# Graph network layers: edge attention, neighbour averaging, edge MLP with maximum

A Trainium2 kernel in raw Bass, and a series of changes to it. Each change is traced through the code, then its result is given.

The kernel runs as stages, each a block in which the engines have their own instruction streams and are ordered only by explicit semaphore waits and increments. Early stages build node tables, slot lists and count matrices in DRAM; later ones compute edge attention, propagate sums over nodes, and judge edges with a two-layer network and a running maximum. `judge_edges` walks 782 chunks of up to 512 edges with two buffer halves `u`. SP loads attributes, injected rows and flags, GpSimd gathers source rows through `ring`, PE transposes and multiplies, the vector engine scans in `hold` and `top`, and ACT copies, rectifies and stores. Each half has its own semaphores, and the targets on them grow by a fixed amount per step.

## The inputs

The reference program's inputs, by name, type and shape:

~~~text
x: float32 [12500, 32]
src: int32 [400000]
dst: int32 [400000]
edge_attr_32: float32 [400000, 32]
L0_gnn_w1_W: float32 [32, 32]
L0_gnn_w1_b: float32 [32]
L0_gnn_w2_W: float32 [32, 32]
L0_gnn_w2_b: float32 [32]
L0_gnn_a: float32 [1, 32]
L2_gnn_W1: float32 [96, 64]
L2_gnn_b1: float32 [64]
L2_gnn_W2: float32 [64, 32]
L2_gnn_b2: float32 [32]
~~~

## The kernel

This version passes the check below. Parts that the changes do not touch are left out, as marked.

~~~python
import concourse.bass as bass
from concourse import mybir
from contextlib import ExitStack
P = 128
N_NODES, N_EDGES, FEAT, HID = 12500, 400000, 32, 64
NH = -(-N_NODES // P)
N_PAD = NH * P
TILES = N_EDGES // P
SUB = 32
BLOCK = 512
N_BLOCKS = -(-(TILES + N_NODES - 1) // BLOCK)
SLOTS = N_BLOCKS * BLOCK
SLOT_COLS = SLOTS // P
N_SUBS = SLOTS // SUB
HI_PART = 14
N_PARTS = NH // HI_PART
MATRIX_PARTS = (slice(0, 4), slice(4, N_PARTS))
CHUNK = 512
LANES = CHUNK // P
GROUPS = 4
CHUNKS = -(-N_EDGES // CHUNK)
GROUP_CHUNKS = -(-CHUNKS // GROUPS)
GROUP_EDGES = GROUP_CHUNKS * CHUNK
E_PAD = GROUPS * GROUP_EDGES
SLOT_BATCH = 31
N_BATCHES = SLOT_COLS // SLOT_BATCH
INFO_SPARE = 13056
NEG = -1.0e30
EPS = 1e-5
Y0_ROW = FEAT + 2
f32, bf16, i32 = mybir.dt.float32, mybir.dt.bfloat16, mybir.dt.int32
ALU = mybir.AluOpType
ACT = mybir.ActivationFunctionType
AX = mybir.AxisListType
class Names:
    pass
def rows_of(ap):
    return bass.IndirectOffsetOnAxis(ap=ap, axis=0)
def over_features(ap):
    return ap.unsqueeze(2).to_broadcast([P, NH, FEAT])
def prepare_constants(nc, sb, sem, pb, D, S):
    zeros = sb("zeros", [P, 7168], f32)
    ones_i = sb("ones_i", [P, 1], i32)
    theta = sb("theta", [P, 25], i32)
    theta_t = sb("theta_t", [P, 25], i32)
    tile_head_cols = -(-(TILES - 1) // P)
    src_pad = sb("src_pad", [P, LANES], i32)
    dst_run = TILES
    dst_sb = sb("dst_sb", [P, dst_run + 1], i32)
    keep = sb("keep", [P, dst_run], bf16)
    neg = sb("neg", [P, dst_run], bf16)
# ... lines 52 to 67 left out
    with nc.Block() as block:
        @block.sync
        def _(sp):
            heads = D.dst[:].rearrange("(t e) -> t e", e=P)[1:TILES, 0:1]
            full = (tile_head_cols - 1) * P
            sp.dma_start(theta[:, 0:tile_head_cols - 1],
                         heads[0:full].rearrange("(r p) o -> p (r o)", p=P),
                         allow_slow_non_contiguous=True).then_inc(heads_loaded, 16)
            sp.dma_start(theta[0:TILES - 1 - full, tile_head_cols - 1:tile_head_cols],
                         heads[full:TILES - 1],
                         allow_slow_non_contiguous=True).then_inc(heads_loaded, 16)
            sp.dma_start(D.edge_table[:, 0:P], D.src[:].rearrange("(t e) -> t e", e=P)).then_inc(table_copied, 16)
            sp.dma_start(D.edge_table[:, P:2 * P], D.dst[:].rearrange("(t e) -> t e", e=P)).then_inc(table_copied, 16)
            runs = D.dst[:].rearrange("(p i) -> p i", p=P)
            sp.wait_ge(dst_edge, 1)
            sp.dma_start(dst_sb[:, 1:dst_run + 1], runs).then_inc(dst_loaded, 16)
            sp.dma_start(dst_sb[1:P, 0:1], runs[0:P - 1, dst_run - 1:dst_run],
                         allow_slow_non_contiguous=True).then_inc(dst_loaded, 16)
            sp.wait_ge(src_zero, 1)
            whole = N_EDGES // CHUNK
            sp.dma_start(S.src_all[:, 0:whole * LANES].rearrange("p (k j) -> p k j", j=LANES),
                         D.src[0:whole * CHUNK].rearrange("(k p j) -> p k j", p=P, j=LANES)).then_inc(src_loaded, 16)
            rest = (N_EDGES - whole * CHUNK) // LANES
            sp.dma_start(S.src_all[0:rest, whole * LANES:(whole + 1) * LANES],
                         D.src[whole * CHUNK:N_EDGES].rearrange("(p j) -> p j", j=LANES)).then_inc(src_loaded, 16)
            sp.wait_ge(keep_made, 1)
            sp.dma_start(D.keep[0:N_EDGES].rearrange("(p i) -> p i", p=P), keep[:]).then_inc(flags_stored, 16)
            sp.wait_ge(neg_made, 1)
            sp.dma_start(D.neg[0:N_EDGES].rearrange("(p i) -> p i", p=P), neg[:]).then_inc(flags_stored, 16)
            pad = (E_PAD - N_EDGES) // P
            sp.dma_start(D.keep[N_EDGES:E_PAD].rearrange("(p i) -> p i", p=P), zero_bf[:, 0:pad]).then_inc(flags_stored, 16)
            sp.dma_start(D.neg[N_EDGES:E_PAD].rearrange("(p i) -> p i", p=P), zero_bf[:, 0:pad]).then_inc(flags_stored, 16)
            sp.wait_ge(table_copied, 32)
            sp.wait_ge(src_loaded, 32)
            sp.wait_ge(flags_stored, 64)
        @block.scalar
        def _(act):
            act.wait_ge(zeroed, 1)
            act.dma_start(D.slot_flags[:].rearrange("(p i) o -> p (i o)", p=P),
                          zeros[:, 0:(SLOTS + P) // P].bitcast(i32)).then_inc(flags_zero, 16)
            per = P * 7168 // FEAT
            for r in range(E_PAD // per):
                act.dma_start(D.inject[r * per:(r + 1) * per, :].rearrange("(p i) f -> p (i f)", p=P),
                              zeros[:]).then_inc(inject_zero, 16)
            act.wait_ge(inject_zero, 16 * (E_PAD // per))
        @block.gpsimd
        def _(pool):
# ... lines 115 to 147 left out
            for r in range(tile_head_cols):
                n = P if r < full else last
                pg.indirect_dma_start(out=D.slot_flags[:], out_offset=rows_of(theta[0:n, r:r + 1]),
                                      in_=ones_i[0:n, :], in_offset=None).then_inc(flags_set, 16)
            pool.wait_ge(flags_set, 16 * tile_head_cols)
        @block.vector
        def _(dve):
            nc.vector.memset(zeros[:], 0.0)
            nc.vector.memset(zero_bf[:], 0.0).then_inc(zeroed, 1)
            nc.vector.memset(dst_sb[:, 0:1], -1).then_inc(dst_edge, 1)
            nc.vector.memset(S.src_all[:], 0).then_inc(src_zero, 1)
            dve.wait_ge(dst_loaded, 32)
            nc.vector.tensor_tensor(keep[:], dst_sb[:, 1:dst_run + 1], dst_sb[:, 0:dst_run],
                                    ALU.is_equal).then_inc(keep_made, 1)
            dve.wait_ge(keep_made, 1)
            nc.vector.tensor_scalar(neg[:], keep[:], 1.0, -NEG, ALU.subtract, ALU.mult).then_inc(neg_made, 1)
            dve.wait_ge(made, 2)
            nc.vector.tensor_copy(S.ident_bf[:], S.ident[:])
def prepare_nodes(nc, sb, sem, pb, D, S):
    STEP = 7
# ... lines 168 to 190 left out
    with nc.Block() as block:
        @block.sync
        def _(sp):
            sp.wait_ge(pad_zero, 1)
            sp.dma_start(S.x[:, 0:full, :], D.x[0:full * P, :].rearrange("(h p) f -> p h f", p=P)).then_inc(x_loaded, 16)
            sp.dma_start(S.x[0:N_NODES - full * P, full, :], D.x[full * P:N_NODES, :]).then_inc(x_loaded, 16)
            sp.dma_start(w_nat[:, 0, :], D.w2_W[:, :]).then_inc(w_loaded, 16)
            sp.dma_start(w_nat[:, 1, :], D.w1_W[:, :]).then_inc(w_loaded, 16)
            sp.dma_start(a_col[:], D.a[:, :].rearrange("o k -> k o"), allow_slow_non_contiguous=True).then_inc(w_loaded, 16)
            sp.dma_start(w_all[FEAT:FEAT + 1, 0, :], D.w2_b[:].unsqueeze(0)).then_inc(w_loaded, 16)
            sp.dma_start(w_all[FEAT:FEAT + 1, 2, :], D.w1_b[:].unsqueeze(0)).then_inc(w_loaded, 16)
            sp.wait_ge(emptied, 4 * (NH // STEP))
            sp.dma_start(D.table0[:, :].rearrange("(h p) f -> p h f", p=P), table[:]).then_inc(stored, 16)
            sp.wait_ge(stored, 16)
        @block.vector
        def _(dve):
            nc.vector.memset(S.x[:, full, :], 0.0).then_inc(pad_zero, 1)
            nc.vector.memset(xt[FEAT:FEAT + 1, :], 1.0)
            nc.vector.memset(w_all[FEAT:FEAT + 1, 1, :], 0.0)
            dve.wait_ge(w_loaded, 80)
            nc.vector.tensor_scalar(a_neg[:], a_col[:].to_broadcast([FEAT, FEAT]), -1.0, None, ALU.mult).then_inc(a_made, 1)
            dve.wait_ge(w_turned, 1)
            nc.vector.tensor_copy(w_all[0:FEAT], p_w[:]).then_inc(w_made, 1)
            dve.wait_ge(x_loaded, 32)
            with dve.Fori(0, NH // STEP) as i:
                dve.wait_ge(x_turned, i)
                nc.vector.tensor_copy(x_step[:], S.x[:, bass.ds(i * STEP, STEP), :]).then_inc(x_staged, 1)
                dve.wait_ge(x_turned, i + 1)
                dve.wait_ge(multiplied, i)
                nc.vector.tensor_copy(xt[0:FEAT, :], p_xt[:, 0:STEP * P]).then_inc(xt_made, 1)
                dve.wait_ge(multiplied, i + 1)
                for bank, n in ((0, 4), (1, 3)):
                    lin = p_lin[:, bank, 0:n * 96].rearrange("p (j c) -> p j c", c=96)
                    at = bass.ds(i * STEP + 4 * bank, n)
                    nc.vector.tensor_copy(table[:, at, :], lin[:, :, 0:2 * FEAT]).then_inc(emptied, 1)
                    nc.vector.tensor_tensor(S.base[:, at, :], x_step[:, 4 * bank:4 * bank + n, :],
                                            lin[:, :, 2 * FEAT:3 * FEAT], ALU.add).then_inc(emptied, 1)
                dve.wait_ge(emptied, 4 * i + 4)
        @block.tensor
        def _(pe):
            pe.wait_ge(w_loaded, 80)
            pe.wait_ge(a_made, 1)
            nc.tensor.transpose(p_w[:, 0, :], w_nat[:, 0, :], S.ident[0:FEAT, 0:FEAT])
# ... lines 234 to 249 left out
def prepare_slots(nc, sb, sem, pb, D, S):
    C, B = SLOT_COLS, SLOT_BATCH
# ... lines 252 to 377 left out
        def _(act):
            with act.Fori(0, N_BATCHES) as i:
                for n, key in enumerate((S.key_hi, S.key_lo)):
                    act.wait_ge(keys_turned, 2 * i + n + 1)
                    nc.scalar.copy(key[:, bass.ds(i * B * P, B * P)],
                                   p_keys[:].rearrange("p b e -> p (b e)")[:, 0:B * P]).then_inc(keys_kept, 1)
        @block.sync
        def _(sp):
            slot_rows = D.slot_flags[:].rearrange("v o -> (v o)")
            sp.dma_start(flags[:, 0, :], slot_rows[0:SLOTS].rearrange("(c p) -> c p", p=P)).then_inc(flags_loaded, 16)
            sp.dma_start(flags[:, 1, :], slot_rows[1:SLOTS + 1].rearrange("(c p) -> c p", p=P)).then_inc(flags_loaded, 16)
            sp.wait_ge(row_made, 1)
            sp.dma_start(D.info[0:1, :], first_row[:]).then_inc(row_stored, 16)
            sp.wait_ge(row_stored, 16)
        @block.gpsimd
        def _(pool):
            with pool.Fori(1, N_BATCHES + 1) as batch:
                pool.wait_ge(flags_loaded, 32)
                pool.wait_ge(ring_ready, batch)
                for j in range(B):
                    nc.gpsimd.indirect_dma_start(out=edges[:, j, :], out_offset=None, in_=D.edge_table[:, :],
                                                 in_offset=rows_of(idx_ring[:, j:j + 1])).then_inc(gathered, 16)
            with pool.Fori(1, N_BATCHES + 1) as batch:
                pool.wait_ge(flags_loaded, 32)
                pool.wait_ge(scat_ready, batch)
                for j in range(B):
                    nc.gpsimd.indirect_dma_start(out=D.info[:, :], out_offset=rows_of(idx_ring[:, j:j + 1]),
                                                 in_=info_ring[:, j, :], in_offset=None).then_inc(scattered, 16)
            pool.wait_ge(scattered, 16 * C)
# ... lines 407 to 424 left out
        def _(sp):
            with nc.allow_non_contiguous_dma(reason="one row of two numbers per node, once"):
                sp.dma_start(own[:], D.info[1:1 + N_PAD, :].rearrange("(h p) c -> p h c", p=P)).then_inc(loaded, 16)
                sp.dma_start(prev[:], D.info[0:N_PAD, :].rearrange("(h p) c -> p h c", p=P)).then_inc(loaded, 16)
# ... lines 429 to 451 left out
        def _(act):
            act.wait_ge(v, S.root_at)
            nc.scalar.activation(end[:], tmp[:], ACT.Sqrt).then_inc(rooted, 1)
def build_matrix(nc, sb, sem, pb, D, S):
    QUARTERS, SLOTS_Q = 4, SUB // 4
# ... lines 457 to 472 left out
        def _(act):
            pair_keys(0, 0)
            with act.Fori(0, N_SUBS // 2) as i:
                for u in range(2):
                    s = i * 2 + u
                    act.wait_ge(hot, s * 2)
                    pair_keys(s * SUB + SUB, 1 - u)
                    act.wait_ge(stored[u], i * 32)
                    for r in range(QUARTERS):
                        act.wait_ge(counted[u], i * QUARTERS + (r + 1))
                        nc.scalar.copy(
                            stage[:, u, :, r * SLOTS_Q:(r + 1) * SLOTS_Q].rearrange("p h (b v) -> p h b v", b=2),
                            counts[:, r % 2, :, 0:4 * NH].rearrange("p b (v h) -> p h b v", h=NH)).then_inc(staged[r % 2], 1)
        @block.vector
        def _(dve):
            with dve.Fori(0, N_SUBS // 2) as i:
                for u in range(2):
                    dve.wait_ge(paired, i * 4 + (2 * u + 2))
                    dve.wait_ge(counted[u], i * QUARTERS)
                    for out, ramp, two, n in ((hot_hi, S.ramp_hi, key2_hi, NH), (hot_lo, S.ramp_lo, key2_lo, P)):
                        nc.vector.tensor_tensor(
                            out[:, u].rearrange("p v (h t) -> p v h t", t=2),
                            ramp[:].rearrange("p (h t) -> p h t", t=2).unsqueeze(1).to_broadcast([P, SUB, n // 2, 2]),
                            two[:, u].unsqueeze(2).to_broadcast([P, SUB, n // 2, 2]), ALU.is_equal).then_inc(hot, 1)
        @block.tensor
        def _(pe):
            with pe.Fori(0, N_SUBS // 2) as i:
                for u in range(2):
                    pe.wait_ge(hot, i * 4 + (2 * u + 2))
                    for r in range(QUARTERS):
                        pe.wait_ge(staged[r % 2], i * 4 + (2 * u + r // 2))
                        for n in range(SLOTS_Q):
                            slot = r * SLOTS_Q + n
                            last = nc.tensor.matmul(counts[:, r % 2, n // 4, NH * (n % 4):NH * (n % 4) + NH],
                                                    hot_lo[:, u, slot, :], hot_hi[:, u, slot, :],
                                                    start=True, stop=True)
                        last.then_inc(counted[u], 1)
        @block.sync
        def _(sp):
            with sp.Fori(0, N_SUBS // 2) as i:
                for u in range(2):
                    for half in range(2):
                        sp.wait_ge(staged[half], i * 4 + (2 * u + 2))
                    for rows, parts in zip(D.matrix, MATRIX_PARTS):
                        sp.dma_start(rows[bass.ds(i * 2 + u, 1), :, :, :].rearrange("s q p x -> p (s q) x"),
                                     stage[:, u].rearrange("p (q h) v -> p q (h v)", q=N_PARTS)[:, parts]).then_inc(stored[u], 16)
            for u in range(2):
                sp.wait_ge(stored[u], 32 * (N_SUBS // 2))
def attend_edges(nc, sb, sem, pb, D, S):
    EACH = GROUPS * LANES
# ... lines 523 to 552 left out
    V = 3
    STEPS = GROUP_CHUNKS
    with nc.Block() as block:
        @block.gpsimd
        def _(pool):
            with pool.Fori(0, STEPS // 2) as i:
                for u in range(2):
                    pool.wait_ge(first_listed, 2)
                    pool.wait_ge(packed[u], i)
                    pool.wait_ge(listed[u], i)
                    for g in range(GROUPS):
                        for j in range(LANES):
                            nc.gpsimd.indirect_dma_start(out=rows[:, u, g, j, :], out_offset=None, in_=D.table0[:, :],
                                                         in_offset=rows_of(ring[:, u, g, j:j + 1])).then_inc(gathered[u], 16)
        @block.tensor
        def _(pe):
            with pe.Fori(0, STEPS // 2) as i:
                for u in range(2):
                    c = i * 2 + u
                    pe.wait_ge(used[1 - u], i + u)
                    pe.wait_ge(packed[u], i + 1)
                    for j in range(LANES):
                        for p_out, w in ((p_val, 0), (p_score, 1)):
                            last = nc.tensor.transpose(p_out[:, j::LANES], pack[:, u, j, w].rearrange("p g f -> p (g f)"), S.ident[:])
                    last.then_inc(turned[u], 1)
                    pe.wait_ge(emptied, c * 2)
                    pe.wait_ge(scanned, c * 2 + 2)
                    for j in range(LANES):
                        nc.tensor.transpose(p_num[:, j, :], num[:, u, j::LANES], S.ident[:])
                    for j in range(LANES):
                        nc.tensor.matmul(p_stat[:, 0, j, :], den[:, u, j::LANES], S.group_pick[:], start=True, stop=True)
                        last = nc.tensor.matmul(p_stat[:, 1, j, :], peak[:, u, 1 + j::LANES], S.group_pick[:], start=True, stop=True)
                    last.then_inc(back[u], 1)
# ... lines 586 to 639 left out
        def _(sp):
            with sp.Fori(0, STEPS // 2) as i:
                for u in range(2):
                    c = i * 2 + u
                    sp.wait_ge(used[u], i)
                    for g in range(GROUPS):
                        first = c * CHUNK + g * GROUP_EDGES
                        sp.dma_start(neg[FEAT * g:FEAT * (g + 1), u],
                                     D.neg[bass.ds(first, CHUNK)].unsqueeze(0).to_broadcast([FEAT, CHUNK])).then_inc(flagged[u], 16)
                    sp.wait_ge(emptied, c * 2 + 2)
                    for g in range(GROUPS):
                        first = c * CHUNK + g * GROUP_EDGES
                        sp.dma_start(D.scan0[bass.ds(first, CHUNK), :].rearrange("(p j) w -> p (j w)", j=LANES),
                                     out[:, u, g].rearrange("p j w -> p (j w)")).then_inc(stored[u], 16)
            for u in range(2):
                sp.wait_ge(stored[u], 16 * GROUPS * (STEPS // 2))
# ... lines 656 to 665 left out
def finish_attention(nc, sb, sem, pb, D, S):
# ... lines 667 to 687 left out
    with nc.Block() as block:
        @block.sync
        def _(sp):
            for g in range(GROUPS - 1):
                e = (g + 1) * GROUP_EDGES - 1
                sp.dma_start(cut[:, g, :], D.scan0[e:e + 1, :].to_broadcast([P, Y0_ROW])).then_inc(cuts, 16)
                sp.dma_start(cut_dst[:, g, :], D.dst[e:e + 2].unsqueeze(0).to_broadcast([P, 2])).then_inc(cuts, 16)
        @block.gpsimd
        def _(pool):
            for h in range(NH):
                nc.gpsimd.indirect_dma_start(out=last[:, h, :], out_offset=None, in_=D.scan0[:, :],
                                             in_offset=rows_of(S.last_edge[:, h:h + 1])).then_inc(gathered, 16)
        @block.vector
        def _(dve):
            dve.wait_ge(cuts, 32 * (GROUPS - 1))
            link(nc.vector.tensor_copy(cut_dst_f[:], cut_dst[:]))
            dve.wait_ge(gathered, 16 * NH)
            link(nc.vector.tensor_copy(top[:], last[:, :, FEAT + 1]))
            for g in range(GROUPS - 1):
# ... lines 707 to 729 left out
        def _(act):
            act.wait_ge(v, at["side"])
            nc.scalar.activation(side[:], side[:], ACT.Exp).then_inc(weighed, 1)
            act.wait_ge(root_go, 1)
            nc.scalar.activation(S.stat[:, 1], S.stat[:, 1], ACT.Sqrt).then_inc(root_done, 1)
def propagate(nc, sb, sem, pb, D, S, name, turn, before, after):
    ROUNDS = 3
    SUBS = BLOCK // SUB
# ... lines 738 to 753 left out
    V = 6
# ... lines 755 to 758 left out
    with nc.Block() as block:
        @block.sync
        def _(sp):
            with sp.Fori(first, first + ROUNDS) as k:
                with sp.Fori(0, N_BLOCKS) as b:
                    for q in range(N_PARTS):
                        sp.wait_ge(used[q], k * N_BLOCKS + b)
                        rows = D.matrix[0] if q < MATRIX_PARTS[0].stop else D.matrix[1]
                        sp.dma_start(part[:, q], rows[bass.ds(b * SUBS, SUBS), q % MATRIX_PARTS[0].stop, :, :]
                                     .rearrange("s p x -> p s x")).then_inc(loaded[q], 16)
        @block.scalar
        def _(act):
            with act.Fori(first, first + ROUNDS) as k:
                with act.Fori(0, N_BLOCKS) as b:
                    n = k * N_BLOCKS + b
                    act.wait_ge(scanned, n)
                    act.dma_start(keep[:], D.slot_flags[bass.ds(b * BLOCK, BLOCK), :].rearrange("v o -> o v")
                                  .to_broadcast([3 * FEAT, BLOCK])).then_inc(flagged, 16)
                    act.wait_ge(stored, n * 16)
                    act.wait_ge(back, n + 1)
                    nc.scalar.copy(out[:], p_out[:]).then_inc(emptied, 1)
                    act.wait_ge(emptied, n + 1)
                    act.dma_start(D.slot_sums[bass.ds(b * BLOCK, BLOCK), :].rearrange("(p j) f -> p (j f)", j=LANES),
                                  out[:].rearrange("p j f -> p (j f)")).then_inc(stored, 16)
            act.wait_ge(root_go, 1)
            nc.scalar.activation(S.stat[:, 1], S.stat[:, 1], ACT.Sqrt).then_inc(root_done, 1)
        @block.tensor
        def _(pe):
            with pe.Fori(first, first + ROUNDS) as k:
                with pe.Fori(0, N_BLOCKS) as b:
# ... lines 789 to 791 left out
                    for q in range(N_PARTS):
                        pe.wait_ge(loaded[q], n * 16 + 16)
                        here = part[:, q].rearrange("p s (h v) -> p s h v", v=SUB)
                        for m in range(HI_PART):
# ... lines 796 to 798 left out
                            if m == HI_PART - 1:
                                last.then_inc(used[q], 1)
                    pe.wait_ge(emptied, n)
                    pe.wait_ge(scanned, n + 1)
                    for j in range(LANES):
# ... lines 804 to 806 left out
        def _(dve):
# ... lines 808 to 811 left out
            with dve.Fori(first, first + ROUNDS) as k:
                def step(ins, nth):
                    ins.then_inc(v, 1)
                    dve.wait_ge(v, k * V + (base + nth - first * V))
# ... lines 816 to 820 left out
                with dve.Fori(0, N_BLOCKS) as b:
                    n = k * N_BLOCKS + b
                    dve.wait_ge(flagged, n * 16 + 16)
                    dve.wait_ge(carried, n)
                    dve.wait_ge(back, n)
# ... lines 826 to 829 left out
                    nc.vector.tensor_copy(carry[:], slot_sum[:, BLOCK - 1:]).then_inc(carried, 1)
                dve.wait_ge(gathered, (k + 1) * 16 * NH)
                dve.wait_ge(splitted, k + 1)
                step(nc.vector.tensor_tensor(sums[:], sums[:], over_features(after[:]), ALU.mult), 5)
# ... lines 834 to 838 left out
        def _(pool):
            with pool.Fori((first + 1) * 16 * N_BLOCKS, (first + ROUNDS + 1) * 16 * N_BLOCKS, 16 * N_BLOCKS) as blocks_stored:
                pool.wait_ge(S.tables_done, 1)
                pool.wait_ge(stored, blocks_stored)
                for h in range(NH):
                    nc.gpsimd.indirect_dma_start(out=sums[:, h, :], out_offset=None, in_=D.slot_sums[:, :],
                                                 in_offset=rows_of(S.last_slot[:, h:h + 1])).then_inc(gathered, 16)
def spread_nodes(nc, sb, sem, pb, D, S):
    stored = sem("spread_table_stored")
    placed = sem("spread_rows_placed")
    with nc.Block() as block:
        @block.sync
        def _(sp):
            sp.dma_start(D.table2[:, :].rearrange("(h p) f -> p h f", p=P), S.x[:]).then_inc(stored, 16)
            sp.wait_ge(stored, 16)
        @block.gpsimd
        def _(pool):
            for h in range(NH):
                nc.gpsimd.indirect_dma_start(out=D.inject[:, :], out_offset=rows_of(S.first_edge[:, h:h + 1]),
                                             in_=S.x[:, h, :], in_offset=None).then_inc(placed, 16)
            pool.wait_ge(placed, 16 * NH)
def judge_edges(nc, sb, sem, pb, D, S):
    WIDE = 3 * FEAT
# ... lines 862 to 868 left out
    w1 = sb("w1_2", [WIDE, HID], f32)
    w2 = sb("w2_2", [HID, P], f32)
    b1 = sb("b1_2", [HID, 1], f32)
    p_feat = pb("p_feat", [WIDE, 2, CHUNK], f32)
    p_hid = pb("p_hid", [HID, CHUNK], f32)
    p_msg = pb("p_msg", [P, 2, CHUNK], f32)
    p_back = pb("p_back", [P, LANES, FEAT], f32)
    def pair_of(what):
        return [sem(f"judge_{what}_{u}") for u in range(2)]
    begun = sem("judge_first_states_made")
    w_loaded = sem("judge_weights_loaded")
    first_listed = sem("judge_first_sources_listed")
    listed, gathered, loaded, turned = pair_of("sources_listed"), pair_of("rows_gathered"), pair_of("rows_loaded"), pair_of("rows_turned")
    copied, held, lifted, rectified = pair_of("features_copied"), pair_of("dst_held"), pair_of("hidden_multiplied"), pair_of("hidden_rectified")
    sent, topped, back = pair_of("messages_multiplied"), pair_of("maxima_scanned"), pair_of("maxima_turned_back")
    emptied, stored = pair_of("out_emptied"), pair_of("out_stored")
    STEPS = CHUNKS
    assert STEPS % 2 == 0
    last_edges = N_EDGES - (STEPS - 1) * CHUNK
    def skewed(eng, stage):
        with eng.Fori(0, STEPS // 2 - 1) as i:
            stage(i * 2 + 1, 1, i)
            stage(i * 2 + 2, 0, i + 1)
        stage(STEPS - 1, 1, STEPS // 2 - 1)
    def before(u, n):
        return (0, n) if u else (1, n - 1)
    with nc.Block() as block:
        @block.gpsimd
        def _(pool):
            with pool.Fori(0, STEPS // 2) as i:
                for u in range(2):
                    pool.wait_ge(first_listed, 2)
                    pool.wait_ge(turned[u], i)
                    pool.wait_ge(listed[u], i)
                    for j in range(LANES):
                        nc.gpsimd.indirect_dma_start(out=rows[:, u, j, 0:FEAT], out_offset=None, in_=D.table2[:, :],
                                                     in_offset=rows_of(ring[:, u, j:j + 1])).then_inc(gathered[u], 16)
        @block.sync
        def _(sp):
            sp.wait_ge(begun, 1)
            sp.dma_start(w1[0:FEAT, :], D.W1[0:FEAT, :]).then_inc(w_loaded, 16)
            sp.dma_start(w1[FEAT:2 * FEAT, :], D.W1[2 * FEAT:3 * FEAT, :]).then_inc(w_loaded, 16)
            sp.dma_start(w1[2 * FEAT:3 * FEAT, :], D.W1[FEAT:2 * FEAT, :]).then_inc(w_loaded, 16)
            sp.dma_start(w2[:, 0:FEAT], D.W2[:, :]).then_inc(w_loaded, 16)
            sp.dma_start(b1[:], D.b1[:].unsqueeze(1), allow_slow_non_contiguous=True).then_inc(w_loaded, 16)
            def load(k, u, n):
                at = bass.ds(k * CHUNK, CHUNK)
                sp.dma_start(rows[0:n // LANES, u, :, FEAT:2 * FEAT],
                             D.attr[bass.ds(k * CHUNK, n), :].rearrange("(p j) f -> p j f", j=LANES)).then_inc(loaded[u], 16)
                sp.dma_start(rows[:, u, :, 2 * FEAT:WIDE],
                             D.inject[at, :].rearrange("(p j) f -> p j f", j=LANES)).then_inc(loaded[u], 16)
                sp.dma_start(flags[0:FEAT, u], D.neg[at].unsqueeze(0).to_broadcast([FEAT, CHUNK])).then_inc(loaded[u], 16)
                sp.dma_start(flags[2 * FEAT:WIDE, u], D.keep[at].unsqueeze(0).to_broadcast([FEAT, CHUNK])).then_inc(loaded[u], 16)
            with sp.Fori(0, STEPS // 2 - 1) as i:
                for u in range(2):
                    sp.wait_ge(turned[u], i)
                    sp.wait_ge(topped[u], i)
                    load(i * 2 + u, u, CHUNK)
            for u in range(2):
                sp.wait_ge(turned[u], STEPS // 2 - 1)
                sp.wait_ge(topped[u], STEPS // 2 - 1)
                load(STEPS - 2 + u, u, last_edges if u else CHUNK)
        @block.tensor
        def _(pe):
            def turn(u, n):
                pe.wait_ge(copied[u], n)
                pe.wait_ge(held[u], n)
                pe.wait_ge(loaded[u], n * 64 + 64)
                pe.wait_ge(gathered[u], n * (16 * LANES) + 16 * LANES)
                for j in range(LANES):
                    last = nc.tensor.transpose(p_feat[:, u, j::LANES], rows[:, u, j, :], S.ident[:])
                last.then_inc(turned[u], 1)
            def lift(u, n):
                pe.wait_ge(rectified[1 - u], n if u == 0 else n + 1)
                pe.wait_ge(copied[u], n + 1)
                pe.wait_ge(held[u], n + 1)
                nc.tensor.matmul(p_hid[:], w1[:], feat[:, u], start=True, stop=True).then_inc(lifted[u], 1)
            def send(u, n):
                pe.wait_ge(topped[u], n)
                pe.wait_ge(rectified[u], n + 1)
                nc.tensor.matmul(p_msg[:, u], w2[:], hidden[:, u], start=True, stop=True).then_inc(sent[u], 1)
            def turn_back(u, n):
                pe.wait_ge(emptied[1 - u], n if u == 0 else n + 1)
                pe.wait_ge(topped[u], n + 1)
                for j in range(LANES):
                    last = nc.tensor.matmul(p_back[:, j, :], best[:, u, j::LANES], S.ident[0:FEAT, 0:FEAT], start=True, stop=True)
                last.then_inc(back[u], 1)
            def stage(k, u, n):
                turn(u, n)
                send(*before(u, n))
                lift(u, n)
                turn_back(*before(u, n))
            pe.wait_ge(w_loaded, 80)
            turn(0, 0)
            lift(0, 0)
            skewed(pe, stage)
            send(1, STEPS // 2 - 1)
            turn_back(1, STEPS // 2 - 1)
        @block.vector
        def _(dve):
            nc.vector.memset(rows[:, 1, :, FEAT:2 * FEAT], 0.0)
            nc.vector.memset(w2[:], 0.0)
            nc.vector.memset(feat[2 * FEAT:WIDE, 1, CHUNK - 1:], 0.0)
            nc.vector.memset(best[:, 1, CHUNK - 1:], NEG).then_inc(begun, 1)
            dve.wait_ge(begun, 1)
            def hold(u, n):
                dve.wait_ge(lifted[u], n)
                dve.wait_ge(held[1 - u], n if u == 0 else n + 1)
                dve.wait_ge(loaded[u], n * 64 + 64)
                dve.wait_ge(turned[u], n + 1)
                nc.vector.tensor_tensor_scan(out=feat[2 * FEAT:WIDE, u], data0=flags[2 * FEAT:WIDE, u],
                                             data1=p_feat[2 * FEAT:WIDE, u],
                                             initial=feat[2 * FEAT:WIDE, 1 - u, CHUNK - 1:],
                                             op0=ALU.mult, op1=ALU.add).then_inc(held[u], 1)
            def top(u, n):
                dve.wait_ge(back[u], n)
                dve.wait_ge(topped[1 - u], n if u == 0 else n + 1)
                dve.wait_ge(sent[u], n + 1)
                nc.vector.tensor_tensor_scan(out=best[:, u], data0=flags[0:FEAT, u], data1=p_msg[0:FEAT, u],
                                             initial=best[:, 1 - u, CHUNK - 1:],
                                             op0=ALU.add, op1=ALU.max).then_inc(topped[u], 1)
            def stage(k, u, n):
                hold(u, n)
                top(*before(u, n))
            hold(0, 0)
            skewed(dve, stage)
            top(1, STEPS // 2 - 1)
        @block.scalar
        def _(act):
            for u in range(2):
                nc.scalar.copy(ring[:, u], S.src_all[:, u * LANES:(u + 1) * LANES]).then_inc(first_listed, 1)
            act.wait_ge(w_loaded, 80)
            def copy(k, u, n):
                act.wait_ge(lifted[u], n)
                act.wait_ge(turned[u], n + 1)
                nc.scalar.copy(feat[0:2 * FEAT, u], p_feat[0:2 * FEAT, u]).then_inc(copied[u], 1)
                act.wait_ge(gathered[u], n * (16 * LANES) + 16 * LANES)
                nc.scalar.copy(ring[:, u], S.src_all[:, bass.ds(k * LANES + 2 * LANES, LANES)]).then_inc(listed[u], 1)
            def rectify(u, n):
                act.wait_ge(sent[u], n)
                act.wait_ge(lifted[u], n + 1)
                nc.scalar.activation(hidden[:, u], p_hid[:], ACT.Relu, bias=b1[:, 0:1]).then_inc(rectified[u], 1)
            def put_out(k, u, n):
                act.wait_ge(stored[u], n * 16)
                act.wait_ge(back[u], n + 1)
                nc.scalar.copy(out[:, u], p_back[:]).then_inc(emptied[u], 1)
                act.wait_ge(emptied[u], n + 1)
                act.dma_start(D.scan2[bass.ds(k * CHUNK, CHUNK), :].rearrange("(p j) f -> p (j f)", j=LANES),
                              out[:, u].rearrange("p j f -> p (j f)")).then_inc(stored[u], 16)
            def stage(k, u, n):
                copy(k, u, n)
                rectify(u, n)
                put_out(k - 1, *before(u, n))
            copy(0, 0, 0)
            rectify(0, 0)
            skewed(act, stage)
            put_out(STEPS - 1, 1, STEPS // 2 - 1)
            for u in range(2):
                act.wait_ge(stored[u], 16 * (STEPS // 2))
def finish_judging(nc, sb, sem, pb, D, S):
    S.square = sb("square_finish_judging", [P, NH, FEAT], f32)
# ... lines 1030 to 1042 left out
    with nc.Block() as block:
        @block.sync
        def _(sp):
            sp.dma_start(b2[:], D.b2[:].unsqueeze(0).to_broadcast([P, FEAT])).then_inc(b2_loaded, 16)
        @block.gpsimd
        def _(pool):
            for h in range(NH):
                nc.gpsimd.indirect_dma_start(out=best[:, h, :], out_offset=None, in_=D.scan2[:, :],
                                             in_offset=rows_of(S.last_edge[:, h:h + 1])).then_inc(gathered, 16)
        @block.vector
        def _(dve):
            link(nc.vector.tensor_scalar(none[:], S.has_edges[:], 1.0, -2.0 * NEG, ALU.subtract, ALU.mult))
            dve.wait_ge(b2_loaded, 16)
            dve.wait_ge(gathered, 16 * NH)
            link(nc.vector.tensor_tensor(best[:], best[:], b2[:].unsqueeze(1).to_broadcast([P, NH, FEAT]), ALU.add))
            link(nc.vector.tensor_tensor(best[:], best[:], over_features(none[:]), ALU.add))
            link(nc.vector.tensor_tensor(best[:], best[:], S.x[:], ALU.max))
            link(nc.vector.tensor_tensor(S.work[:], best[:], S.x[:], ALU.add))
            normalize(nc, dve, root_done, root_go, link, S.work, S, S.x)
        @block.scalar
        def _(act):
            act.wait_ge(root_go, 1)
            nc.scalar.activation(S.stat[:, 1], S.stat[:, 1], ACT.Sqrt).then_inc(root_done, 1)
def write_out(nc, sem, D, S):
    stored = sem("output_stored")
    full = N_NODES // P
    with nc.Block() as block:
        @block.sync
        def _(sp):
            sp.dma_start(D.out[0:full * P, :].rearrange("(h p) f -> p h f", p=P), S.x[:, 0:full, :]).then_inc(stored, 16)
            sp.dma_start(D.out[full * P:N_NODES, :], S.x[0:N_NODES - full * P, full, :]).then_inc(stored, 16)
            sp.wait_ge(stored, 32)
def graph_layers(nc, x, src, dst, attr, w1_W, w1_b, w2_W, w2_b, a, W1, b1, W2, b2, out, upto=99):
    D = Names()
    D.x, D.src, D.dst, D.attr, D.out = x, src, dst, attr, out
    D.w1_W, D.w1_b, D.w2_W, D.w2_b, D.a = w1_W, w1_b, w2_W, w2_b, a
    D.W1, D.b1, D.W2, D.b2 = W1, b1, W2, b2
    def dram(name, shape, dt):
        return nc.dram_tensor(name, shape, dt, kind="Internal").ap()
    D.slot_flags = dram("slot_flags", [SLOTS + P, 1], i32)
    D.edge_table = dram("edge_table", [TILES, 2 * P], i32)
    D.keep = dram("keep_flags", [E_PAD], bf16)
    D.neg = dram("neg_flags", [E_PAD], bf16)
    D.inject = dram("inject", [E_PAD + N_PAD, FEAT], f32)
    D.table0 = dram("table0", [N_PAD, 2 * FEAT], f32)
    D.table2 = dram("table2", [N_PAD, FEAT], f32)
    D.info = dram("info", [INFO_SPARE + SLOTS, 2], i32)
    D.matrix = [dram(f"matrix{n}", [N_SUBS, parts.stop - parts.start, P, HI_PART * SUB], bf16)
                for n, parts in enumerate(MATRIX_PARTS)]
    D.scan0 = dram("scan0", [E_PAD, Y0_ROW], f32)
    D.scan2 = dram("scan2", [CHUNKS * CHUNK, FEAT], f32)
    D.slot_sums = dram("slot_sums", [SLOTS, FEAT], f32)
    with ExitStack() as whole:
        def keeper(stack, alloc, prefix=""):
            return lambda name, *spec: stack.enter_context(alloc(prefix + name, *spec))
        sb = keeper(whole, nc.sbuf_tensor)
        sem = keeper(whole, nc.semaphore)
        S = Names()
        S.tables_done = sem("tables_done")
        S.part_loaded = [sem(f"propagate_part{q}_loaded") for q in range(N_PARTS)]
        S.part_multiplied = [sem(f"propagate_part{q}_multiplied") for q in range(N_PARTS)]
        S.block_sems = [sem("propagate_" + what) for what in (
            "x_split", "flags_loaded", "block_scanned", "carry_kept", "block_turned_back", "block_emptied",
            "block_stored", "sums_gathered")]
        S.x = sb("x_sb", [P, NH, FEAT], f32)
        S.base = sb("base", [P, NH, FEAT], f32)
        S.work = sb("work", [P, NH, FEAT], f32)
        S.stat = sb("stat", [P, 2, NH], f32)
        S.ident = sb("ident", [P, P], f32)
        S.ident_bf = sb("ident_bf", [P, P], bf16)
        S.before = sb("before", [P, P], f32)
        S.group_pick = sb("group_pick", [P, GROUPS], f32)
        S.part_sum = sb("part_sum", [3 * FEAT, FEAT], f32)
        S.ramp_hi = sb("ramp_hi", [P, NH], bf16)
        S.ramp_lo = sb("ramp_lo", [P, P], bf16)
        S.slot_id = sb("slot_id", [P, SLOT_COLS], f32)
        S.node_id = sb("node_id", [P, NH], f32)
        S.src_all = sb("src_all", [P, E_PAD // P + 2 * LANES], i32)
        S.has_edges, S.mean_scale, S.norm_scale, S.one_scale = (
            sb(name, [P, NH], f32) for name in ("has_edges", "mean_scale", "norm_scale", "one_scale"))
        S.last_slot, S.last_edge, S.first_edge = (
            sb(name, [P, NH], i32) for name in ("last_slot", "last_edge", "first_edge"))
        def stage(build, *more):
            with ExitStack() as local:
                prefix = "_".join([build.__name__, *more[:1], ""])
                build(nc, keeper(local, nc.sbuf_tensor, prefix), sem, keeper(local, nc.psum_tensor, prefix), D, S, *more)
        stages = [lambda: stage(prepare_constants), lambda: stage(prepare_nodes)]
        def matrix():
            with ExitStack() as local:
                S.key_hi = keeper(local, nc.sbuf_tensor)("key_hi_all", [P, SLOTS + SUB], bf16)
                S.key_lo = keeper(local, nc.sbuf_tensor)("key_lo_all", [P, SLOTS + SUB], bf16)
                stage(prepare_slots)
                stage(prepare_ends)
                stage(build_matrix)
        stages += [matrix, lambda: stage(attend_edges), lambda: stage(finish_attention),
                   lambda: stage(propagate, "mean", 0, S.one_scale, S.mean_scale),
                   lambda: stage(spread_nodes), lambda: stage(judge_edges), lambda: stage(finish_judging),
                   lambda: stage(propagate, "norm", 1, S.norm_scale, S.norm_scale)]
        for run in stages[:upto]:
            run()
        write_out(nc, sem, D, S)
_INS = ["x", "src", "dst", "edge_attr_32", "L0_gnn_w1_W", "L0_gnn_w1_b", "L0_gnn_w2_W", "L0_gnn_w2_b", "L0_gnn_a",
        "L2_gnn_W1", "L2_gnn_b1", "L2_gnn_W2", "L2_gnn_b2"]
def kernel(**inputs):
# ... lines 1147 to 1152 left out
    for name in _INS:
        a = _np.ascontiguousarray(inputs[name])
        arrays[f"in_{name}_dram"] = a
        args.append(nc.dram_tensor(f"in_{name}_dram", a.shape, _mybir.dt.from_np(a.dtype), kind="ExternalInput").ap())
    args.append(nc.dram_tensor("out_dram", (N_NODES, FEAT), _mybir.dt.float32, kind="ExternalOutput").ap())
# ... lines 1158 to 1161 left out
~~~

## The check

Each version is built for the chip and then run in the instruction-level simulator with its race detector on. The run must end, and the outputs must be finite and agree with the reference within bounds. A version can fail by a data race (a PSUM bank conflict among them), a semaphore race, a deadlock, NaN or inf, wrong values, a read of memory that it has not written, or a refusal by the build. The simulator fills memory that was never written with NaN and refuses most reads of bytes that still belong to an earlier tile.

## Change 1, to the kernel above

~~~diff
--- before.py
+++ after.py
@@ -1,6 +1,7 @@
 import concourse.bass as bass
 from concourse import mybir
 from contextlib import ExitStack
+from types import SimpleNamespace
 P = 128
 N_NODES, N_EDGES, FEAT, HID = 12500, 400000, 32, 64
 NH = -(-N_NODES // P)
@@ -32,8 +33,6 @@
 ALU = mybir.AluOpType
 ACT = mybir.ActivationFunctionType
 AX = mybir.AxisListType
-class Names:
-    pass
 def rows_of(ap):
     return bass.IndirectOffsetOnAxis(ap=ap, axis=0)
 def over_features(ap):
@@ -933,7 +932,7 @@
             def turn(u, n):
                 pe.wait_ge(copied[u], n)
                 pe.wait_ge(held[u], n)
-                pe.wait_ge(loaded[u], n * 64 + 64)
+                pe.wait_ge(loaded[u], n * 48 + 48)
                 pe.wait_ge(gathered[u], n * (16 * LANES) + 16 * LANES)
                 for j in range(LANES):
                     last = nc.tensor.transpose(p_feat[:, u, j::LANES], rows[:, u, j, :], S.ident[:])
@@ -1073,10 +1072,8 @@
             sp.dma_start(D.out[full * P:N_NODES, :], S.x[0:N_NODES - full * P, full, :]).then_inc(stored, 16)
             sp.wait_ge(stored, 32)
 def graph_layers(nc, x, src, dst, attr, w1_W, w1_b, w2_W, w2_b, a, W1, b1, W2, b2, out, upto=99):
-    D = Names()
-    D.x, D.src, D.dst, D.attr, D.out = x, src, dst, attr, out
-    D.w1_W, D.w1_b, D.w2_W, D.w2_b, D.a = w1_W, w1_b, w2_W, w2_b, a
-    D.W1, D.b1, D.W2, D.b2 = W1, b1, W2, b2
+    D = SimpleNamespace(x=x, src=src, dst=dst, attr=attr, w1_W=w1_W, w1_b=w1_b, w2_W=w2_W, w2_b=w2_b, a=a,
+                        W1=W1, b1=b1, W2=W2, b2=b2, out=out)
     def dram(name, shape, dt):
         return nc.dram_tensor(name, shape, dt, kind="Internal").ap()
     D.slot_flags = dram("slot_flags", [SLOTS + P, 1], i32)
@@ -1097,7 +1094,7 @@
             return lambda name, *spec: stack.enter_context(alloc(prefix + name, *spec))
         sb = keeper(whole, nc.sbuf_tensor)
         sem = keeper(whole, nc.semaphore)
-        S = Names()
+        S = SimpleNamespace()
         S.tables_done = sem("tables_done")
         S.part_loaded = [sem(f"propagate_part{q}_loaded") for q in range(N_PARTS)]
         S.part_multiplied = [sem(f"propagate_part{q}_multiplied") for q in range(N_PARTS)]
@@ -1118,10 +1115,10 @@
         S.slot_id = sb("slot_id", [P, SLOT_COLS], f32)
         S.node_id = sb("node_id", [P, NH], f32)
         S.src_all = sb("src_all", [P, E_PAD // P + 2 * LANES], i32)
-        S.has_edges, S.mean_scale, S.norm_scale, S.one_scale = (
-            sb(name, [P, NH], f32) for name in ("has_edges", "mean_scale", "norm_scale", "one_scale"))
-        S.last_slot, S.last_edge, S.first_edge = (
-            sb(name, [P, NH], i32) for name in ("last_slot", "last_edge", "first_edge"))
+        for name in ("has_edges", "mean_scale", "norm_scale", "one_scale"):
+            vars(S)[name] = sb(name, [P, NH], f32)
+        for name in ("last_slot", "last_edge", "first_edge"):
+            vars(S)[name] = sb(name, [P, NH], i32)
         def stage(build, *more):
             with ExitStack() as local:
                 prefix = "_".join([build.__name__, *more[:1], ""])
~~~

The change replaces the `Names` class with `SimpleNamespace`, sets some fields of `S` through `vars(S)`, and lowers the target of `turn`'s wait on `loaded[u]` from `n * 64 + 64` to `n * 48 + 48`. Two things are to be checked: whether every field of `D` and `S` that the stages read is still set, and whether `turn`'s wait guarantees that both loads into `rows[:, u]` have landed.

`SimpleNamespace(x=x, src=src, ...)` receives 14 keywords, and three of the removed lines set the same 14 names. Later fields such as `D.slot_flags` are plain attribute stores, which the class accepts. `vars(S)[name]` writes into the object's own dictionary, so the seven fields from `has_edges` to `first_edge` exist as before and are allocated in the same order. Every field is still set.

`load` issues four DMAs per step on `loaded[u]`, 16 each: `D.attr`, `D.inject`, `D.neg`, `D.keep`. `turn(0, 0)` now goes on at 48, and its transposes read `rows[:, u, j, :]`, whose columns `FEAT:2 * FEAT` come from the `D.attr` load. All four DMAs are in flight together.

The Trainium skill's page on DMA says that completion is not FIFO per issuing engine. `D.inject`, `D.neg` and `D.keep` can therefore make up 48 while attribute rows are still arriving, and `gathered[u]` counts only the indexed rows. Different sets of DMAs meet the same wait, which is a semaphore race at the first step.

Verdict: it fails with a semaphore race.

Result: the version failed with a semaphore race.

~~~text
SemaphoreRace: PE (I-3091) waits for semaphore $215 judge_rows_loaded_0 >= 48, which can be met by SP (I-3049) (incremented it to 16), SP (I-3050) (incremented it to 32), SP (I-3053) (incremented it to 48) and also by SP (I-3050) (incremented it to 32), SP (I-3053) (incremented it to 48), SP (I-3054) (incremented it to 64): on hardware the wait may pass after either.
~~~

## Change 2, to the kernel above

~~~diff
--- before.py
+++ after.py
@@ -881,7 +881,7 @@
     listed, gathered, loaded, turned = pair_of("sources_listed"), pair_of("rows_gathered"), pair_of("rows_loaded"), pair_of("rows_turned")
     copied, held, lifted, rectified = pair_of("features_copied"), pair_of("dst_held"), pair_of("hidden_multiplied"), pair_of("hidden_rectified")
     sent, topped, back = pair_of("messages_multiplied"), pair_of("maxima_scanned"), pair_of("maxima_turned_back")
-    emptied, stored = pair_of("out_emptied"), pair_of("out_stored")
+    emptied, stored, flagged = pair_of("out_emptied"), pair_of("out_stored"), pair_of("neg_flags_loaded")
     STEPS = CHUNKS
     assert STEPS % 2 == 0
     last_edges = N_EDGES - (STEPS - 1) * CHUNK
@@ -911,29 +911,28 @@
             sp.dma_start(w1[2 * FEAT:3 * FEAT, :], D.W1[FEAT:2 * FEAT, :]).then_inc(w_loaded, 16)
             sp.dma_start(w2[:, 0:FEAT], D.W2[:, :]).then_inc(w_loaded, 16)
             sp.dma_start(b1[:], D.b1[:].unsqueeze(1), allow_slow_non_contiguous=True).then_inc(w_loaded, 16)
-            def load(k, u, n):
+            def load(k, u, n, before_last):
                 at = bass.ds(k * CHUNK, CHUNK)
+                sp.wait_ge(turned[u], before_last)
+                sp.wait_ge(held[u], before_last)
                 sp.dma_start(rows[0:n // LANES, u, :, FEAT:2 * FEAT],
                              D.attr[bass.ds(k * CHUNK, n), :].rearrange("(p j) f -> p j f", j=LANES)).then_inc(loaded[u], 16)
                 sp.dma_start(rows[:, u, :, 2 * FEAT:WIDE],
                              D.inject[at, :].rearrange("(p j) f -> p j f", j=LANES)).then_inc(loaded[u], 16)
-                sp.dma_start(flags[0:FEAT, u], D.neg[at].unsqueeze(0).to_broadcast([FEAT, CHUNK])).then_inc(loaded[u], 16)
                 sp.dma_start(flags[2 * FEAT:WIDE, u], D.keep[at].unsqueeze(0).to_broadcast([FEAT, CHUNK])).then_inc(loaded[u], 16)
+                sp.wait_ge(topped[u], before_last)
+                sp.dma_start(flags[0:FEAT, u], D.neg[at].unsqueeze(0).to_broadcast([FEAT, CHUNK])).then_inc(flagged[u], 16)
             with sp.Fori(0, STEPS // 2 - 1) as i:
                 for u in range(2):
-                    sp.wait_ge(turned[u], i)
-                    sp.wait_ge(topped[u], i)
-                    load(i * 2 + u, u, CHUNK)
+                    load(i * 2 + u, u, CHUNK, i)
             for u in range(2):
-                sp.wait_ge(turned[u], STEPS // 2 - 1)
-                sp.wait_ge(topped[u], STEPS // 2 - 1)
-                load(STEPS - 2 + u, u, last_edges if u else CHUNK)
+                load(STEPS - 2 + u, u, last_edges if u else CHUNK, STEPS // 2 - 1)
         @block.tensor
         def _(pe):
             def turn(u, n):
                 pe.wait_ge(copied[u], n)
                 pe.wait_ge(held[u], n)
-                pe.wait_ge(loaded[u], n * 64 + 64)
+                pe.wait_ge(loaded[u], n * 48 + 48)
                 pe.wait_ge(gathered[u], n * (16 * LANES) + 16 * LANES)
                 for j in range(LANES):
                     last = nc.tensor.transpose(p_feat[:, u, j::LANES], rows[:, u, j, :], S.ident[:])
@@ -948,10 +947,11 @@
                 pe.wait_ge(rectified[u], n + 1)
                 nc.tensor.matmul(p_msg[:, u], w2[:], hidden[:, u], start=True, stop=True).then_inc(sent[u], 1)
             def turn_back(u, n):
+                pe.wait_ge(w_loaded, 80)
                 pe.wait_ge(emptied[1 - u], n if u == 0 else n + 1)
                 pe.wait_ge(topped[u], n + 1)
                 for j in range(LANES):
-                    last = nc.tensor.matmul(p_back[:, j, :], best[:, u, j::LANES], S.ident[0:FEAT, 0:FEAT], start=True, stop=True)
+                    last = nc.tensor.transpose(p_back[:, j, :], best[:, u, j::LANES], S.ident[0:FEAT, 0:FEAT])
                 last.then_inc(back[u], 1)
             def stage(k, u, n):
                 turn(u, n)
@@ -999,11 +999,11 @@
                 nc.scalar.copy(ring[:, u], S.src_all[:, u * LANES:(u + 1) * LANES]).then_inc(first_listed, 1)
             act.wait_ge(w_loaded, 80)
             def copy(k, u, n):
+                act.wait_ge(gathered[u], n * (16 * LANES) + 16 * LANES)
+                nc.scalar.copy(ring[:, u], S.src_all[:, bass.ds(k * LANES + 2 * LANES, LANES)]).then_inc(listed[u], 1)
                 act.wait_ge(lifted[u], n)
                 act.wait_ge(turned[u], n + 1)
                 nc.scalar.copy(feat[0:2 * FEAT, u], p_feat[0:2 * FEAT, u]).then_inc(copied[u], 1)
-                act.wait_ge(gathered[u], n * (16 * LANES) + 16 * LANES)
-                nc.scalar.copy(ring[:, u], S.src_all[:, bass.ds(k * LANES + 2 * LANES, LANES)]).then_inc(listed[u], 1)
             def rectify(u, n):
                 act.wait_ge(sent[u], n)
                 act.wait_ge(lifted[u], n + 1)
@@ -1072,7 +1072,7 @@
             sp.dma_start(D.out[0:full * P, :].rearrange("(h p) f -> p h f", p=P), S.x[:, 0:full, :]).then_inc(stored, 16)
             sp.dma_start(D.out[full * P:N_NODES, :], S.x[0:N_NODES - full * P, full, :]).then_inc(stored, 16)
             sp.wait_ge(stored, 32)
-def graph_layers(nc, x, src, dst, attr, w1_W, w1_b, w2_W, w2_b, a, W1, b1, W2, b2, out, upto=99):
+def graph_layers(nc, x, src, dst, attr, w1_W, w1_b, w2_W, w2_b, a, W1, b1, W2, b2, out, upto=99, only=None):
     D = Names()
     D.x, D.src, D.dst, D.attr, D.out = x, src, dst, attr, out
     D.w1_W, D.w1_b, D.w2_W, D.w2_b, D.a = w1_W, w1_b, w2_W, w2_b, a
@@ -1123,6 +1123,8 @@
         S.last_slot, S.last_edge, S.first_edge = (
             sb(name, [P, NH], i32) for name in ("last_slot", "last_edge", "first_edge"))
         def stage(build, *more):
+            if only and build.__name__ not in only:
+                return
             with ExitStack() as local:
                 prefix = "_".join([build.__name__, *more[:1], ""])
                 build(nc, keeper(local, nc.sbuf_tensor, prefix), sem, keeper(local, nc.psum_tensor, prefix), D, S, *more)
~~~

The change counts the `D.neg` load on a new semaphore `flagged[u]`, issues the other loads of a step earlier, refills `ring` earlier, and makes `turn_back` use transposes. Two things are to be checked: whether the increments of `loaded[u]` reach the targets that `turn` and `hold` wait for, and whether `top` reads `flags[0:FEAT, u]` only after the load counted on `flagged[u]` has landed.

`load` now gives `loaded[u]` three increments of 16 per step, from `D.attr`, `D.inject` and `D.keep`, because `D.neg` counts on `flagged[u]`. After the pass `i = 0`, `loaded[0]` stands at 48. `turn(0, 0)` asks for `n * 48 + 48`, which is 48, and raises `turned[0]` to 1. `hold(0, 0)` still asks for `n * 64 + 64`, which is 64, so the vector engine stops 16 short.

The next increments of `loaded[0]` come from `load` at `i = 1`, `u = 0`. There SP passes `sp.wait_ge(turned[u], before_last)` and stops at `sp.wait_ge(held[u], before_last)`, which needs `held[0]` at 1. The scan of `hold(0, 0)` is what raises it, and that scan stands behind the wait for 64. The circle is closed.

At the last step `top` waits on `back[u]`, `topped[1 - u]` and `sent[u]`, none of which follows that step's `D.neg` DMA, so its read of `flags[0:FEAT, u]` is unordered. That second fault is not met: `hold(0, 0)` precedes every `top` on the vector engine. The version deadlocks.

Verdict: it deadlocks.

Result: the version deadlocked.

~~~text
DeadlockException: Deadlock detected!
simulate(): machine quiescent with 10 timeline(s) still parked — deadlock:
  Core 0: SP waits for DVE, DVE waits for SP.
  The program has branches, so an instruction said to be still to come may never run.
  Core 0: SP is stuck at I-4494 (FusedRegOps, just before kernel.py:918): judge_dst_held_0 (Sem221) is 0 and must be >= 1. DVE I-3218 (TensorScalarPtr, kernel.py:979) would add 1, but comes 1 instruction after I-3217, where DVE is stuck; 1 more instruction would add to it.
  Core 0: DVE is stuck at I-3217 (EventSemaphore, just before kernel.py:979): judge_rows_loaded_0 (Sem215) is 48 and must be >= 64. SP I-3049 (DMACopy, kernel.py:918) adds 16 on each pass of its loop, and SP is stuck in that loop at I-4494; 5 more instructions would add to it.
[cut]
~~~

## Change 3, to the kernel above

~~~diff
--- before.py
+++ after.py
@@ -881,7 +881,7 @@
     listed, gathered, loaded, turned = pair_of("sources_listed"), pair_of("rows_gathered"), pair_of("rows_loaded"), pair_of("rows_turned")
     copied, held, lifted, rectified = pair_of("features_copied"), pair_of("dst_held"), pair_of("hidden_multiplied"), pair_of("hidden_rectified")
     sent, topped, back = pair_of("messages_multiplied"), pair_of("maxima_scanned"), pair_of("maxima_turned_back")
-    emptied, stored = pair_of("out_emptied"), pair_of("out_stored")
+    emptied, stored, flagged = pair_of("out_emptied"), pair_of("out_stored"), pair_of("neg_flags_loaded")
     STEPS = CHUNKS
     assert STEPS % 2 == 0
     last_edges = N_EDGES - (STEPS - 1) * CHUNK
@@ -911,29 +911,29 @@
             sp.dma_start(w1[2 * FEAT:3 * FEAT, :], D.W1[FEAT:2 * FEAT, :]).then_inc(w_loaded, 16)
             sp.dma_start(w2[:, 0:FEAT], D.W2[:, :]).then_inc(w_loaded, 16)
             sp.dma_start(b1[:], D.b1[:].unsqueeze(1), allow_slow_non_contiguous=True).then_inc(w_loaded, 16)
-            def load(k, u, n):
+            def load(k, u, n, before_last):
                 at = bass.ds(k * CHUNK, CHUNK)
+                sp.wait_ge(turned[u], before_last)
+                sp.wait_ge(held[u], before_last)
                 sp.dma_start(rows[0:n // LANES, u, :, FEAT:2 * FEAT],
                              D.attr[bass.ds(k * CHUNK, n), :].rearrange("(p j) f -> p j f", j=LANES)).then_inc(loaded[u], 16)
                 sp.dma_start(rows[:, u, :, 2 * FEAT:WIDE],
                              D.inject[at, :].rearrange("(p j) f -> p j f", j=LANES)).then_inc(loaded[u], 16)
-                sp.dma_start(flags[0:FEAT, u], D.neg[at].unsqueeze(0).to_broadcast([FEAT, CHUNK])).then_inc(loaded[u], 16)
                 sp.dma_start(flags[2 * FEAT:WIDE, u], D.keep[at].unsqueeze(0).to_broadcast([FEAT, CHUNK])).then_inc(loaded[u], 16)
+                sp.wait_ge(begun, 1)
+                sp.wait_ge(topped[u], before_last)
+                sp.dma_start(flags[0:FEAT, u], D.neg[at].unsqueeze(0).to_broadcast([FEAT, CHUNK])).then_inc(flagged[u], 16)
             with sp.Fori(0, STEPS // 2 - 1) as i:
                 for u in range(2):
-                    sp.wait_ge(turned[u], i)
-                    sp.wait_ge(topped[u], i)
-                    load(i * 2 + u, u, CHUNK)
+                    load(i * 2 + u, u, CHUNK, i)
             for u in range(2):
-                sp.wait_ge(turned[u], STEPS // 2 - 1)
-                sp.wait_ge(topped[u], STEPS // 2 - 1)
-                load(STEPS - 2 + u, u, last_edges if u else CHUNK)
+                load(STEPS - 2 + u, u, last_edges if u else CHUNK, STEPS // 2 - 1)
         @block.tensor
         def _(pe):
             def turn(u, n):
                 pe.wait_ge(copied[u], n)
                 pe.wait_ge(held[u], n)
-                pe.wait_ge(loaded[u], n * 64 + 64)
+                pe.wait_ge(loaded[u], n * 48 + 48)
                 pe.wait_ge(gathered[u], n * (16 * LANES) + 16 * LANES)
                 for j in range(LANES):
                     last = nc.tensor.transpose(p_feat[:, u, j::LANES], rows[:, u, j, :], S.ident[:])
@@ -948,10 +948,11 @@
                 pe.wait_ge(rectified[u], n + 1)
                 nc.tensor.matmul(p_msg[:, u], w2[:], hidden[:, u], start=True, stop=True).then_inc(sent[u], 1)
             def turn_back(u, n):
+                pe.wait_ge(w_loaded, 80)
                 pe.wait_ge(emptied[1 - u], n if u == 0 else n + 1)
                 pe.wait_ge(topped[u], n + 1)
                 for j in range(LANES):
-                    last = nc.tensor.matmul(p_back[:, j, :], best[:, u, j::LANES], S.ident[0:FEAT, 0:FEAT], start=True, stop=True)
+                    last = nc.tensor.transpose(p_back[:, j, :], best[:, u, j::LANES], S.ident[0:FEAT, 0:FEAT])
                 last.then_inc(back[u], 1)
             def stage(k, u, n):
                 turn(u, n)
@@ -974,7 +975,7 @@
             def hold(u, n):
                 dve.wait_ge(lifted[u], n)
                 dve.wait_ge(held[1 - u], n if u == 0 else n + 1)
-                dve.wait_ge(loaded[u], n * 64 + 64)
+                dve.wait_ge(loaded[u], n * 48 + 48)
                 dve.wait_ge(turned[u], n + 1)
                 nc.vector.tensor_tensor_scan(out=feat[2 * FEAT:WIDE, u], data0=flags[2 * FEAT:WIDE, u],
                                              data1=p_feat[2 * FEAT:WIDE, u],
@@ -983,6 +984,7 @@
             def top(u, n):
                 dve.wait_ge(back[u], n)
                 dve.wait_ge(topped[1 - u], n if u == 0 else n + 1)
+                dve.wait_ge(flagged[u], n * 16 + 16)
                 dve.wait_ge(sent[u], n + 1)
                 nc.vector.tensor_tensor_scan(out=best[:, u], data0=flags[0:FEAT, u], data1=p_msg[0:FEAT, u],
                                              initial=best[:, 1 - u, CHUNK - 1:],
@@ -999,11 +1001,11 @@
                 nc.scalar.copy(ring[:, u], S.src_all[:, u * LANES:(u + 1) * LANES]).then_inc(first_listed, 1)
             act.wait_ge(w_loaded, 80)
             def copy(k, u, n):
+                act.wait_ge(gathered[u], n * (16 * LANES) + 16 * LANES)
+                nc.scalar.copy(ring[:, u], S.src_all[:, bass.ds(k * LANES + 2 * LANES, LANES)]).then_inc(listed[u], 1)
                 act.wait_ge(lifted[u], n)
                 act.wait_ge(turned[u], n + 1)
                 nc.scalar.copy(feat[0:2 * FEAT, u], p_feat[0:2 * FEAT, u]).then_inc(copied[u], 1)
-                act.wait_ge(gathered[u], n * (16 * LANES) + 16 * LANES)
-                nc.scalar.copy(ring[:, u], S.src_all[:, bass.ds(k * LANES + 2 * LANES, LANES)]).then_inc(listed[u], 1)
             def rectify(u, n):
                 act.wait_ge(sent[u], n)
                 act.wait_ge(lifted[u], n + 1)
@@ -1072,7 +1074,7 @@
             sp.dma_start(D.out[0:full * P, :].rearrange("(h p) f -> p h f", p=P), S.x[:, 0:full, :]).then_inc(stored, 16)
             sp.dma_start(D.out[full * P:N_NODES, :], S.x[0:N_NODES - full * P, full, :]).then_inc(stored, 16)
             sp.wait_ge(stored, 32)
-def graph_layers(nc, x, src, dst, attr, w1_W, w1_b, w2_W, w2_b, a, W1, b1, W2, b2, out, upto=99):
+def graph_layers(nc, x, src, dst, attr, w1_W, w1_b, w2_W, w2_b, a, W1, b1, W2, b2, out, upto=99, only=None):
     D = Names()
     D.x, D.src, D.dst, D.attr, D.out = x, src, dst, attr, out
     D.w1_W, D.w1_b, D.w2_W, D.w2_b, D.a = w1_W, w1_b, w2_W, w2_b, a
@@ -1123,6 +1125,8 @@
         S.last_slot, S.last_edge, S.first_edge = (
             sb(name, [P, NH], i32) for name in ("last_slot", "last_edge", "first_edge"))
         def stage(build, *more):
+            if only and build.__name__ not in only:
+                return
             with ExitStack() as local:
                 prefix = "_".join([build.__name__, *more[:1], ""])
                 build(nc, keeper(local, nc.sbuf_tensor, prefix), sem, keeper(local, nc.psum_tensor, prefix), D, S, *more)
~~~

The change counts the `D.neg` load on `flagged[u]`, waited for in `top`, issues the other loads before the wait on `topped[u]`, refills `ring` earlier, and makes `turn_back` use transposes. Two things are to be checked: whether `rows[:, u]` and `flags[2 * FEAT:WIDE, u]` are reloaded only after their last readers, and whether `ring[:, u]` is rewritten only after the gathers that read it.

`rows[:, u]` is read by the four transposes of `turn(u, n)`, the last of which raises `turned[u]` to `n + 1`; the Trainium skill's TensorE page says matmuls complete in program order. `flags[2 * FEAT:WIDE, u]` is read by `hold(u, n)`, which raises `held[u]` to `n + 1`. The next `load` on that half waits for both values before its three DMAs. Hence 48(n + 1) is everything issued when `turn` and `hold` wait, and the target needs every DMA. `topped[u]` and `flagged[u]` bound the `D.neg` load likewise. SP's wait on `topped[u]` for step k - 2 needs loads only up to step k - 1, already issued.

Four gathers per step read `ring[:, u]` and add 64 to `gathered[u]`. `copy` waits for 64(n + 1) before rewriting, and the following gathers wait for `listed[u]` at `n + 1`, so that sum covers every gather issued. Those of step n need `first_listed` at 2 and `turned[u]` and `listed[u]` at n, so the earlier wait closes no circle. The transposes into `p_back` give the product with the identity.

Verdict: it passes the check.

Result: the version passed the check.
